# A change to a kernel

A Trainium2 kernel in raw Bass. Each change is traced through the code before it is run; then its result is given, and at the end why.

## The inputs

From the reference program:

~~~python
kernel_name = 'mk_audio_tower_d1_tok_audfeat2048_r4_64c16b'
~~~

The reference program's inputs, by name, type and shape:

~~~text
x: float32 [64, 96, 512]
L0_attn_Wq: float32 [2048, 512]
L0_attn_Wk: float32 [512, 512]
L0_attn_Wv: float32 [512, 512]
L0_attn_Wo: float32 [512, 2048]
L0_attn_qn_w: float32 [128]
L0_attn_kn_w: float32 [128]
L0_ffn_w1: float32 [1408, 512]
L0_ffn_w2: float32 [1408, 512]
L0_ffn_w3: float32 [512, 1408]
~~~

## The kernel

This version passes the check below. Parts that the changes do not touch are left out, as marked.

~~~python
import numpy as np
import concourse.bass as bass
from concourse import mybir
from contextlib import ExitStack
FP32 = mybir.dt.float32
F32R = mybir.dt.float32r
F16 = mybir.dt.float16
I32 = mybir.dt.int32
ALU = mybir.AluOpType
ACT = mybir.ActivationFunctionType
AX = mybir.AxisListType
MAX_OP = bass.bass_isa.ReduceOp.max
ADD_OP = bass.bass_isa.ReduceOp.add
B, CH, T = 64, 32, 512
P = 128
GB = P // CH
NG = B // GB
NT = T // P
STEPS = GB * NT
DMA = 16
START = 1
TOK_SCALE = float(np.float32(1.0 / np.sqrt(np.sqrt(32.0)))) ** 2
D = 512
KD = D // P
HEADS, KV, HD = 16, 4, 128
FF = 1408
Q_AT, K_AT, V_AT, O_AT = 0, KD * HEADS * HD, KD * (HEADS + KV) * HD, KD * (HEADS + 2 * KV) * HD
ATTN_W = O_AT + HEADS * D
FFN_W = 3 * KD * FF
ATTN_PARTS = ((Q_AT, K_AT), (K_AT, V_AT), (V_AT, O_AT), (O_AT, ATTN_W))
A_CHUNK, F_CHUNK = 1024, FF
A_CHUNKS, F_CHUNKS = ATTN_W // A_CHUNK, FFN_W // F_CHUNK
LN_EPS, RMS_EPS, GAMMA_EPS = 1e-5, 1e-6, 1e-8
X_SCALE = 2.0 ** 11
class Weights:
    def __init__(self, sb):
        self.attn = sb("attn_slots", [P, (A_CHUNKS + 1) * A_CHUNK])
        self.ffn = sb("ffn_w", [P, FFN_W], F16)
        self.scale = sb("w_scale", [P, 4])
        self.eps_q, self.eps_k = sb("eps_q", [P, 1]), sb("eps_k", [P, 1])
        self.o_unscale = sb("o_unscale", [P, 1])
        self.halves = self.attn[:, :].bitcast(F16)
    def raw(self, c):
        return self.attn[:, (c + 1) * A_CHUNK:(c + 2) * A_CHUNK]
    def half(self, at, n, low):
        c, off = divmod(at, A_CHUNK)
        start = (2 * c + low) * A_CHUNK + off
        return self.halves[:, start:start + n]
    def hi(self, at, n):
        return self.half(at, n, 0)
    def lo(self, at, n):
        return self.half(at, n, 1)
    def ternary(self, c):
        return self.ffn[:, c * F_CHUNK:(c + 1) * F_CHUNK]
LOOK, MAXIMA_AT = 6, 2
def score_ring():
    order = {}
    for period in range(NG + 1):
        rows = [("row", period, k) for k in range(STEPS)] if period < NG else []
        maxima = [("max", period - 1)] if 1 <= period <= NG else []
# ... lines 61 to 67 stand in the diff
        def pb(name):
            return ctx.enter_context(nc.psum_tensor(name, [P, T], FP32))
        def sem(name):
            return ctx.enter_context(nc.semaphore(name))
        NB, NV, NE, NS = 3, 2, 3 * GB, 3
# ... lines 73 to 81 stand in the diff
        max_parts = sb("max_parts", [P, 2, STEPS], F32R)
        max_t = sb("max_t", [2 * STEPS, P])
# ... lines 84 to 92 stand in the diff
        thr_of, nthr_of = sb("w_thr_of", [P, F_CHUNKS]), sb("w_nthr_of", [P, F_CHUNKS])
        S = [pb(f"score_rows{n}") for n in range(NS)]
# ... lines 95 to 112 stand in the diff
        a_scaled, a_hi, a_lo = sem("w_a_scaled"), sem("w_a_hi"), sem("w_a_lo")
        f_below, f_done = sem("w_f_below"), sem("w_f_done")
        ring = score_ring()
# ... lines 116 to 155 stand in the diff
                for part in range(2):
                    row = QP[g % NB][3 * CH + part:3 * CH + part + 1, :, :].bitcast(FP32)
                    sp.dma_start(row, max_t[part * STEPS:(part + 1) * STEPS, :]).then_inc(max_in, DMA)
            def load_attn(c):
                if c >= NA:
# ... lines 161 to 262 stand in the diff
                for u in range(2, STEPS + 2):
                    if u < STEPS:
                        exps(g, u)
# ... lines 266 to 276 stand in the diff
                n = ring["row", g, k]
                dve.wait_ge(s_full, n + 1)
                nc.vector.reduce_max(row_max[:, g % 2, k:k + 1], S[n % NS][:, :], AX.X).then_inc(s_free, 1)
            def split_maxima(g):
                dve.wait_ge(s_free, ring["row", g, STEPS - 1] + 1)
                if g > 0:
                    dve.wait_ge(s_full, ring["max", g - 1] + 1)
                nc.vector.tensor_scalar(max_parts[:, 0, :], row_max[:, g % 2, :], -1.0, None, ALU.mult
                                        ).then_inc(max_split, 1)
                dve.wait_ge(max_split, 2 * g + 1)
                nc.vector.scalar_tensor_tensor(max_parts[:, 1, :], row_max[:, g % 2, :], -1.0,
                                               max_parts[:, 0, :].bitcast(FP32), ALU.mult, ALU.subtract
                                               ).then_inc(max_split, 1)
            def take_transposed(g):
                n = ring["max", g]
                dve.wait_ge(s_full, n + 1)
                if g > 0:
# ... lines 294 to 330 stand in the diff
                                            ).then_inc(folded, 1)
                steps = [0]
                def link(ins):
                    steps[0] += 1
# ... lines 335 to 341 stand in the diff
                link(nc.vector.tensor_scalar(W.scale[:, :], tmp[:, :], 2.0 ** 10, None, ALU.mult))
                link(nc.vector.tensor_tensor(tmp[:, :], W.scale[:, :], W.scale[:, :], ALU.mult))
                link(nc.vector.tensor_scalar(W.eps_q[:, :], tmp[:, 0:1], HD * RMS_EPS * X_SCALE ** 2, None, ALU.mult))
                link(nc.vector.tensor_scalar(W.eps_k[:, :], tmp[:, 1:2], RMS_EPS * X_SCALE ** 2, None, ALU.mult))
                link(nc.vector.tensor_tensor(tmp[:, 0:1], pow2[:, 2:3], pow2[:, 3:4], ALU.mult))
                link(nc.vector.tensor_scalar(W.o_unscale[:, :], tmp[:, 0:1], 2.0 ** -15, None, ALU.mult))
                for m, (lo, hi) in enumerate(ATTN_PARTS):
                    n = (hi - lo) // A_CHUNK
                    last = nc.vector.tensor_copy(scale_of[:, lo // A_CHUNK:hi // A_CHUNK],
                                                 W.scale[:, m:m + 1].to_broadcast([P, n]))
                link(last)
                link(nc.vector.tensor_scalar(tmp[:, 0:3], fsum_all[:, :], 1.0 / (FF * D), GAMMA_EPS, ALU.mult, ALU.add))
                for m in range(3):
                    of = slice(m * KD, (m + 1) * KD)
                    mean = tmp[:, m:m + 1].to_broadcast([P, KD])
# ... lines 357 to 370 stand in the diff
            for k in range(STEPS):
                maximum(0, k)
            split_maxima(0)
            for k in range(EARLY):
                maximum(1, k)
                if k == TAKE:
                    take_transposed(0)
            for g in range(NG):
                if g == MEASURED:
                    scales()
                if g + 1 < NG:
                    for k in range(EARLY, STEPS):
                        maximum(g + 1, k)
                    split_maxima(g + 1)
                for k in range(EARLY):
                    if g + 2 < NG:
# ... lines 387 to 399 stand in the diff
                if n >= NS:
                    pe.wait_ge(s_free, n - NS + 1)
                return S[n % NS]
# ... lines 403 to 409 stand in the diff
            def transpose_maxima(g):
                pe.wait_ge(max_split, 2 * (g + 1))
                bank = enter_ring(ring["max", g])
                nc.tensor.matmul(bank[0:2 * STEPS, 0:P], max_parts[:, :, :].bitcast(FP32), ident[:, :],
                                 start=True, stop=True).then_inc(s_full, 1)
            def cols(g, u):
                n = STEPS * g + u
                i, b = u // GB, u % GB
                if u == 0:
                    pe.wait_ge(max_in, 2 * DMA * (g + 1))
                if n >= 3:
# ... lines 421 to 440 stand in the diff
                if u >= MAX_AT and g + 2 < NG:
                    rows(g + 2, u - MAX_AT)
                if u == MAX_AT + TAKE and g + 1 < NG:
                    transpose_maxima(g + 1)
                if u < STEPS:
# ... lines 446 to 453 stand in the diff
                rows(0, k)
            for k in range(LOOK):
                rows(1, k)
                if k == TAKE:
                    transpose_maxima(0)
            cols(0, 0)
            cols(0, 1)
# ... lines 461 to 466 stand in the diff
BT = P // SEQ
G = HEADS // KV
KF = FF // P
V_SHIFT = 2.0 ** -16
def blocks(nc, W, h1, tables_in, norm_in, mask_in, ident_in, out):
    with ExitStack() as ctx:
        def sb(name, shape, dt=FP32):
            return ctx.enter_context(nc.sbuf_tensor(name, shape, dt))
        def sem(name):
            return ctx.enter_context(nc.semaphore(name))
        PROJ = [ctx.enter_context(nc.psum_tensor(f"proj{n}", [P, D], FP32)) for n in range(2)]
        TR = [ctx.enter_context(nc.psum_tensor(f"transposed{n}", [P, D], FP32)) for n in range(2)]
        FB = [ctx.enter_context(nc.psum_tensor(f"ffn_sum{n}", [P, D], FP32)) for n in range(BT)]
        SCORES = TR[1]
        ffn_w = W.ffn
# ... lines 482 to 509 left out
        rden = sb("row_sums_inv", [P, HEADS])
# ... lines 511 to 519 left out
        const_in, const_set = sem("b_const_in"), sem("b_const_set")
        ln_in, res_in, out_done = sem("b_ln_in"), sem("b_res_in"), sem("b_out_done")
        ln1_var, ln1_rstd, ln1 = sem("b_ln1_var"), sem("b_ln1_rstd"), sem("b_ln1")
        ln2_var, ln2_rstd, ln2 = sem("b_ln2_var"), sem("b_ln2_rstd"), sem("b_ln2")
        xt, x_hi, x_lo = sem("b_xt"), sem("b_x_hi"), sem("b_x_lo")
        proj, squared, ssum, roped_a, roped_b = (sem("b_proj"), sem("b_squared"), sem("b_ssum"), sem("b_roped_a"),
                                                 sem("b_roped_b"))
        added, mean_sq, rms, q_ready, v_out = (sem("b_added"), sem("b_mean_sq"), sem("b_rms"), sem("b_q_ready"),
                                               sem("b_v_out"))
        qkt, qkt_out = sem("b_qkt"), sem("b_qkt_out")
        scored, masked, sub, exped, probs = (sem("b_scored"), sem("b_masked"), sem("b_sub"), sem("b_exped"),
                                             sem("b_probs"))
        soft = sem("b_soft")
        ln1_self, ln2_self = sem("b_ln1_self"), sem("b_ln2_self")
        taken, pt_out, pv, c_hi, c_lo = sem("b_taken"), sem("b_pt_out"), sem("b_pv"), sem("b_c_hi"), sem("b_c_lo")
        o_sum, h2_done = sem("b_o_sum"), sem("b_h2_done")
        xt2, x2_hi, x2_lo = sem("b_xt2"), sem("b_x2_hi"), sem("b_x2_lo")
        f1, tanhed, gated, hid_hi, hid_lo = (sem("b_f1"), sem("b_tanhed"), sem("b_gated"), sem("b_hid_hi"),
                                             sem("b_hid_lo"))
        w3, o_out = sem("b_w3"), sem("b_o_out")
        NPROJ = 2 + KV
        FG = [range(0, 4), range(4, 8), range(8, KF)]
        NF = len(FG)
# ... lines 543 to 553 left out
        def bcast(ap, shape, at):
            return ap.unsqueeze(at).to_broadcast(shape)
# ... lines 556 to 560 left out
        def _(sp):
            sp.dma_start(h_ln[:, :], h1[0:P, :]).then_inc(ln_in, DMA)
            for dst, src in ((tables[:, :, :], tables_in), (norm_w[:, :, :], norm_in), (mask[:, :], mask_in),
                             (ident[:, :], ident_in)):
                sp.dma_start(dst, src).then_inc(const_in, DMA)
            def body(n, attn, ffn):
                if attn and not (isinstance(n, int) and n + 1 >= NTT):
                    sp.wait_ge(ln1, n + 1)
                    sp.dma_start(h_ln[:, :], h1[bass.ds((n + 1) * P, P), :]).then_inc(ln_in, DMA)
                if attn:
                    sp.wait_ge(h2_done, n)
                    sp.dma_start(h_res[:, :], h1[bass.ds(n * P, P), :]).then_inc(res_in, DMA)
                if ffn:
                    sp.wait_ge(o_out, n + START)
                    sp.dma_start(out[bass.ds((n - 1) * P, P), :], o_tile[:, :]).then_inc(out_done, DMA)
            over_tiles(sp, body)
            sp.wait_ge(out_done, DMA * NTT + START)
        @block.gpsimd
        def _(pool):
# ... lines 580 to 582 left out
            def rope_sum(n, c):
                pool.wait_ge(roped_b, 5 * n + c + 1)
                nc.gpsimd.tensor_tensor(rope[:, c, :], ra[c % 2][:, :], rb[c % 2][:, :], ALU.add).then_inc(added, 1)
                pool.wait_ge(mean_sq, 5 * n + c + 1)
                of = slice(G * c, G * c + G)
                nc.gpsimd.tensor_tensor(rr[:, of], ms[:, of], minus_half[:, 0:G], ALU.pow).then_inc(rms, 1)
# ... lines 589 to 591 left out
                nc.gpsimd.tensor_tensor(view, view, bcast(rr[:, of], [P, G, HD], 2), ALU.mult).then_inc(q_ready, 1)
# ... lines 593 to 595 left out
            def body(n, attn, ffn):
                if not attn:
# ... lines 598 to 606 left out
        def _(act):
            def take_x(n):
                act.wait_ge(xt, n + 1)
                nc.scalar.copy(xh[:, :], TR[0][:, :]).then_inc(x_hi, 1)
# ... lines 611 to 615 left out
            def tanh(n, f):
                w = len(FG[f]) * P
                act.wait_ge(f1, 2 * NF * n + 2 * f + 1)
                act.wait_ge(gated, NF * n + f + START)
                nc.scalar.activation(th[:, 0:w], FB[2 * (f % 2)][:, 0:w], ACT.Tanh, scale=0.5 / X_SCALE
                                     ).then_inc(tanhed, 1)
            def hidden_hi(n, f):
                tiles = FG[f]
                act.wait_ge(gated, NF * n + f + 1 + START)
                nc.scalar.mul(hh[:, tiles[0]:tiles[-1] + 1, :].rearrange("p k t -> p (k t)"),
                              hid[:, 0:len(tiles) * P], 2.0 ** -6).then_inc(hid_hi, 1)
            def take_qk(n, c):
                act.wait_ge(qkt, 5 * n + c + 1)
                src = TR[c % 2][:, :]
                if c == 0:
                    nc.scalar.copy(kT[:, :, :].rearrange("p h t -> p (h t)"), src).then_inc(qkt_out, 1)
                else:
                    nc.scalar.copy(qT[:, c - 1, :].rearrange("p (b g t) -> p g b t", g=G, b=BT),
# ... lines 634 to 636 left out
            def body(n, attn, ffn):
                last = isinstance(n, int) and n + 1 >= NTT
                if attn:
                    for c in range(1, KV):
                        square(n, c)
                if ffn:
                    act.wait_ge(xt2, n)
                    nc.scalar.copy(x2h[:, :], TR[1][:, :]).then_inc(x2_hi, 1)
                if attn:
# ... lines 646 to 648 left out
                for f in range(NF):
                    for m in range(2):
                        if ffn and m == 0:
                            tanh(n - 1, f)
                        if attn:
                            for c in TRANSPOSE_AT.get((f, m), []):
                                take_qk(n, c)
                        if attn and (f, m) == (NF - 1, 1):
                            act.wait_ge(sub, n + 1)
                            nc.scalar.activation(pr[:, :, :], sd[:, :, :], ACT.Exp).then_inc(exped, 1)
                        if ffn and m == 1:
                            hidden_hi(n - 1, f)
                if attn:
                    if not last:
                        take_x(n + 1)
                    act.wait_ge(pv, n + 1)
                    for b in range(BT):
                        nc.scalar.copy(context(ch, b), weighed(b)).then_inc(c_hi, 1)
                    if not last:
# ... lines 668 to 670 left out
        def _(dve):
            for start in (o_out, gated, out_done):
                dve.sem_inc(start, START)
            nc.vector.memset(minus_half[:, :], -0.5).then_inc(const_set, 1)
            def ln_stats(n, m, src, var_done, self_sem):
# ... lines 676 to 680 left out
                nc.vector.tensor_scalar(var[:, m, :], mv[:, m, 1:2], LN_EPS, X_SCALE ** -2, ALU.add, ALU.mult
                                        ).then_inc(var_done, 1)
            def ln_apply(n, m, src, dst, rstd_done, done):
                dve.wait_ge(rstd_done, n + 1)
                nc.vector.tensor_scalar(dst, src, mv[:, m, 0:1], rstd[:, m, :], ALU.subtract, ALU.mult
                                        ).then_inc(done, 1)
            def x_low(n):
                dve.wait_ge(x_hi, n + 1)
                nc.vector.tensor_tensor(xl[:, :], TR[0][:, :], xh[:, :], ALU.subtract).then_inc(x_lo, 1)
            def rotate(n, c):
# ... lines 691 to 698 left out
                nc.vector.tensor_tensor(a, y, bcast(tables[:, w, :], [P, G, HD], 1), ALU.mult).then_inc(roped_a, 1)
                nc.vector.tensor_tensor(b[:, :, 0:half], y[:, :, half:HD],
                                        bcast(tables[:, w + 1, 0:half], [P, G, half], 1), ALU.mult
# ... lines 702 to 705 left out
                nc.vector.tensor_reduce(ss[:, G * c:G * c + G], sq[c % 2][:, :].rearrange("p (h d) -> p h d", d=HD),
                                        AX.X, ALU.add).then_inc(ssum, 1)
                dve.wait_ge(ssum, 5 * n + c + 1)
                of = slice(G * c, G * c + G)
# ... lines 710 to 712 left out
                else:
                    nc.vector.tensor_scalar(ms[:, of], ss[:, of], W.eps_q[:, :], None, ALU.add).then_inc(mean_sq, 1)
            def gate(n, f):
                w = len(FG[f]) * P
                dve.wait_ge(tanhed, NF * n + f + 1)
                dve.wait_ge(f1, 2 * NF * n + 2 * f + 2)
                nc.vector.scalar_tensor_tensor(hid[:, 0:w], th[:, 0:w], 1.0, FB[2 * (f % 2) + 1][:, 0:w],
                                               ALU.add, ALU.mult).then_inc(gated, 1)
            def hidden_lo(n, f):
                tiles = FG[f]
                dve.wait_ge(hid_hi, NF * n + f + 1)
# ... lines 724 to 727 left out
                dve.wait_ge(hid_lo, NF * n + f + 1)
            def context_lo(n, b):
                dve.wait_ge(c_hi, BT * n + b + 1)
                nc.vector.tensor_tensor(context(cl, b), weighed(b), context(ch, b), ALU.subtract).then_inc(c_lo, 1)
            dve.wait_ge(ln_in, DMA)
            ln_stats(0, 0, h_ln[:, :], ln1_var, ln1_self)
            dve.wait_ge(const_in, 4 * DMA)
# ... lines 735 to 740 left out
            def body(n, attn, ffn):
                last = isinstance(n, int) and n + 1 >= NTT
# ... lines 743 to 749 left out
                if ffn:
                    dve.wait_ge(x2_hi, n)
                    nc.vector.tensor_tensor(x2l[:, :], TR[1][:, :], x2h[:, :], ALU.subtract).then_inc(x2_lo, 1)
                if attn:
                    rotate(n, KV)
                    if not last:
                        dve.wait_ge(ln_in, DMA * (n + 2))
# ... lines 757 to 762 left out
                def link(ins):
                    step[0] += 1
                    ins.then_inc(soft, 1)
                    dve.wait_ge(soft, 5 * n + step[0])
# ... lines 767 to 771 left out
                if attn:
# ... lines 773 to 775 left out
                    nc.vector.tensor_tensor(sd[:, :, :], sm[:, :, :], bcast(mx[:, :], [P, HEADS, SEQ], 2),
                                            ALU.subtract).then_inc(sub, 1)
# ... lines 778 to 797 left out
                if ffn:
                    dve.wait_ge(w3, n)
                    dve.wait_ge(out_done, DMA * (n - 1) + START)
                    nc.vector.scalar_tensor_tensor(o_tile[:, :], PROJ[1][:, :], 2.0 ** -6, h2[:, :], ALU.mult, ALU.add
                                                   ).then_inc(o_out, 1)
                if attn:
# ... lines 804 to 810 left out
                    dve.wait_ge(res_in, DMA * (n + 1))
                    nc.vector.scalar_tensor_tensor(h2[:, :], PROJ[1][:, :], W.o_unscale[:, :], h_res[:, :], ALU.mult,
                                                   ALU.add).then_inc(h2_done, 1)
# ... lines 814 to 817 left out
        def _(pe):
            pe.wait_ge(const_in, 4 * DMA)
            def transpose(dst, src, last_sem):
                for k in range(KD):
                    t = nc.tensor.transpose(dst[:, k * P:(k + 1) * P], src[:, k * P:(k + 1) * P], ident[:, :])
                t.then_inc(last_sem, 1)
            def split_products(dst, pairs, done):
# ... lines 825 to 828 left out
                t.then_inc(done, 1)
            def project(n, c):
# ... lines 831 to 844 left out
                for k in range(KD):
                    at = (K_AT + k * KV * HD if c == 0 else V_AT + k * KV * HD if c == NPROJ - 1
# ... lines 847 to 858 left out
            def gate_products(n, f, m):
# ... lines 860 to 864 left out
                if f == 2:
                    pe.wait_ge(gated, NF * n + 1 + START)
                for j, t in enumerate(FG[f]):
                    for k in range(KD):
                        at = (m * KD + k) * FF + t * P
                        w = ffn_w[:, at:at + P]
                        dst = FB[2 * (f % 2) + m][:, j * P:(j + 1) * P]
# ... lines 872 to 889 left out
            def down_products(n, tiles):
# ... lines 891 to 896 left out
                for k in tiles:
                    if k == 0 or k in (FG[1][0], FG[2][0]):
                        f = [g[0] for g in FG].index(k)
                        pe.wait_ge(hid_hi, NF * n + f + 1)
                        pe.wait_ge(hid_lo, NF * n + f + 1)
                    at = 2 * KD * FF + k * D
# ... lines 903 to 907 left out
            def weigh_values(n, ffn):
                pe.wait_ge(v_out, n + 1)
                pe.wait_ge(pt_out, n + 1)
                if ffn:
                    pe.wait_ge(gated, NF * n + START)
                for h in range(KV):
                    for b in range(BT):
                        of = slice(b * SEQ, (b + 1) * SEQ)
# ... lines 916 to 918 left out
            def output_products(n, ffn):
                if ffn:
                    pe.wait_ge(o_out, n + START)
                for k in range(HEADS):
# ... lines 923 to 925 left out
                    at = O_AT + k * D
# ... lines 927 to 934 left out
            def body(n, attn, ffn):
                last = isinstance(n, int) and n + 1 >= NTT
# ... lines 937 to 966 left out
def program(nc, qk, vt, w_attn, w_ffn, tables, norm_w, mask, ident, out):
    h1 = nc.dram_tensor("h1_rows", (TOK, D), FP32, kind="Internal").ap()
    with ExitStack() as ctx:
        W = Weights(lambda name, shape, dt=FP32: ctx.enter_context(nc.sbuf_tensor(name, shape, dt)))
# ... lines 971 to 982 left out
    return rotary.astype(np.float32), mask, np.eye(P, dtype=np.float32)
def _tiled(w):
    return w.reshape(-1, P, w.shape[1]).transpose(1, 0, 2).reshape(P, -1)
def kernel(**inputs):
# ... lines 987 to 991 left out
    qk = a["x"][:, :2 * CH].reshape(NG, GB, 2, CH, T)
# ... lines 993 to 997 left out
        "w_attn": np.concatenate([_tiled(a[f"L0_attn_{n}"].T) for n in ("Wq", "Wk", "Wv", "Wo")], axis=1),
        "w_ffn": np.concatenate([_tiled(a[f"L0_ffn_{n}"].T) for n in ("w1", "w2", "w3")], axis=1),
# ... lines 1000 to 1012 left out
~~~

## The check

Each version is built for the chip and then run in the instruction-level simulator with its race detector on. The run must end, and the outputs must be finite and agree with the reference within bounds. A version can fail by a data race, a semaphore race, a deadlock, NaN or inf, wrong values, a read of memory that it has not written, or a refusal by the build. The simulator fills memory that was never written with NaN and refuses most reads of bytes that still belong to an earlier tile.

## Change 1, to the kernel above

~~~diff
--- before.py
+++ after.py
@@ -61,7 +61,10 @@
         for entry in rows[:MAXIMA_AT] + maxima + rows[MAXIMA_AT:]:
             order[entry] = len(order)
     return order
-def token_attention(nc, qk, vt, h1, ident_in, W, w_attn, w_ffn):
+def shares(counts):
+    ends = [sum(counts[:n + 1]) for n in range(len(counts))]
+    return [range(end - count, end) for count, end in zip(counts, ends)]
+def token_attention(nc, qk_raw, vt, h1, ident_in, W, w_attn, w_ffn):
     with ExitStack() as ctx:
         def sb(name, shape, dt=FP32):
             return ctx.enter_context(nc.sbuf_tensor(name, shape, dt))
@@ -73,9 +76,9 @@
         QP = [sb(f"q_parts{n}", [P, GB, T], F32R) for n in range(NB)]
         KP = [sb(f"k_parts{n}", [P, GB, T], F32R) for n in range(NB)]
         VT = [sb(f"v_t{n}", [P, NT, P]) for n in range(NV)]
-        raw = sb("qk_raw", [P, 2, T])
-        high, low = sb("qk_high", [P, 2, T], F32R), sb("qk_low", [P, 2, T], F32R)
+        qk = sb("qk_split", [P, 4, T])
         E = sb("exps", [P, NE, T])
+        SUM = sb("exp_sums", [P, GB, T])
         ident = sb("tok_ident", [P, P])
         ones = sb("tok_ones", [P, CH])
         row_max = sb("row_max", [P, 2, STEPS])
@@ -84,9 +87,9 @@
         den_t = sb("tok_den_t", [P, STEPS, CH])
         rden = sb("tok_rden", [P, STEPS])
         out = sb("tok_out_sum", [P, T])
-        raw_f = [sb(f"raw_ffn{n}", [P, F_CHUNK]) for n in range(2)]
-        amax, fsum = sb("w_amax", [P, A_CHUNKS]), sb("w_fsum", [P, F_CHUNKS])
-        amax4, amax_all = sb("w_amax4", [P, 4]), sb("w_amax_all", [P, 4])
+        raw_f = sb("raw_ffn", [P, F_CHUNK])
+        bound, fsum = sb("w_bound", [P, A_CHUNKS]), sb("w_fsum", [P, F_CHUNKS])
+        bound4, bound_all = sb("w_bound4", [P, 4]), sb("w_bound_all", [P, 4])
         fsum3, fsum_all = sb("w_fsum3", [P, 3]), sb("w_fsum_all", [P, 3])
         tmp, pow2 = sb("w_tmp", [P, 4]), sb("w_pow2", [P, 4])
         scale_of = sb("w_scale_of", [P, A_CHUNKS])
@@ -95,18 +98,21 @@
         ST = [pb(f"score_cols{n}") for n in range(3)]
         OUT = pb("tok_out")
         DEN = pb("tok_den")
-        NA = 8
+        NA, NF = 8, 6
         ident_in_sem = sem("t_ident_in")
         const_set = sem("t_const_set")
-        qk_in, stacked = sem("t_qk_in"), sem("t_stacked")
+        qk_in = [sem(f"t_qk_in{n}") for n in range(2)]
+        stacked = [sem(f"t_stacked{n}") for n in range(2)]
         v_in = [sem(f"t_v_in{n}") for n in range(NV)]
         hi_done, lo_done = sem("t_hi_done"), sem("t_lo_done")
         s_full, s_free, max_split = sem("t_s_full"), sem("t_s_free"), sem("t_max_split")
         max_in = sem("t_max_in")
-        st_done, exp_done, pv_done = sem("t_st_done"), sem("t_exp_done"), sem("t_pv_done")
+        st_done, exp_done = sem("t_st_done"), sem("t_exp_done")
+        summed, out_done, den_done = sem("t_summed"), sem("t_out_done"), sem("t_den_done")
         den_turned, inverted, inverse_out = sem("t_den_turned"), sem("t_inverted"), sem("t_inverse_out")
         h_done, h_out = sem("t_h_done"), sem("t_h_out")
         a_in = [sem(f"w_a_in{n}") for n in range(NA)]
+        fm_in = [sem(f"w_fm_in{n}") for n in range(NF)]
         f_in = [sem(f"w_f_in{n}") for n in range(2)]
         a_stat, f_stat = sem("w_a_stat"), sem("w_f_stat")
         folded, reduced, chain = sem("w_folded"), sem("w_reduced"), sem("w_chain")
@@ -116,40 +122,66 @@
         COPIES = 6 * DMA
         MAX_AT = 2 + STEPS - LOOK
         TAKE = 1
-        VALUES_AT = [7, 9, 10, 11, 13, 15, 16, 17]
-        SPLIT_AT = 14
         EARLY = 14
-        MEASURE_AT, CONVERT_AT = [12, 16], [11, 16]
-        MEASURED = 6
+        MEASURED = 8
         SCALED = 14
-        A_MEASURED = [range(4 * g, 4 * g + 4) if g < A_CHUNKS // 4 else () for g in range(NG)]
-        F_MEASURED = [range(2 * g, 2 * g + 2) if g < MEASURED else () for g in range(NG)]
-        A_CONVERTED = [range(2 * (g - MEASURED), 2 * (g - MEASURED) + 2) if g >= MEASURED else () for g in range(NG)]
-        F_CONVERTED = [()] * MEASURED + [(0,), (1,), (2,), (3,), (4,), (5,), (6, 7), (8, 9), (10,), (11,)]
+        SPLIT_AT = 13
+        A_MEASURE_AT, F_MEASURE_AT, CONVERT_AT = (3, 8, 12), (5, 15), (3, 12, 16)
+        A_MEASURED = shares([2, 3] * 4 + [0] * 8)
+        F_MEASURED = shares([2, 1] * 4 + [0] * 8)
+        A_CONVERTED = shares([0] * 9 + [2, 3, 3, 3, 3, 3, 3])
+        F_CONVERTED = shares([0] * 8 + [1] * 6 + [3, 3])
+        BEFORE_TAIL = 6
+        DEPTH = [2] * 8 + [1] * 6 + [2] * 2
+        SUMS_BEFORE = [sum(GB * d for d in DEPTH[:g]) for g in range(NG + 1)]
+        DENS_BEFORE = [sum(NT - d for d in DEPTH[:g]) for g in range(NG + 1)]
+        OUT_AT = {8: 0, 10: 1, 13: 2, 17: 3}
+        DEN_AT = {1: {12: None, 15: 2, 18: 3}, 2: {15: None, 18: 3}}
         block = ctx.enter_context(nc.Block())
+        def staged(g):
+            return E[:, NE - 4:NE, :] if g == 1 else qk[:, :, :]
+        def split_raw(g):
+            return staged(g)[:, 0:2, :]
+        def split_high(g):
+            return staged(g)[:, 2:4, :].bitcast(F32R)
+        def split_low(g):
+            return staged(g)[:, 0:2, :].bitcast(F32R)
+        def copies(g):
+            return COPIES * (g // 2 + 1)
+        def ffn_stage(c):
+            return W.ffn[:, :].bitcast(FP32)[:, (c % NF) * F_CHUNK:(c % NF + 1) * F_CHUNK]
+        def ffn_raw(c):
+            in_tail = c >= BEFORE_TAIL and (c - BEFORE_TAIL) % 2 == 0
+            return qk[:, :, :].rearrange("p s t -> p (s t)")[:, 0:F_CHUNK] if in_tail else raw_f[:, :]
+        def ffn_raw_in(c):
+            if c < BEFORE_TAIL:
+                return f_in[0], DMA * (c + 1)
+            t = c - BEFORE_TAIL
+            return (f_in[1], DMA * (t // 2 + 1)) if t % 2 == 0 else (f_in[0], DMA * (BEFORE_TAIL + t // 2 + 1))
         @block.sync
         def _(sp):
             def load_qk(g):
-                if g > 0:
-                    sp.wait_ge(lo_done, g)
-                sp.dma_start(raw[:, :, :], qk[g, :, :, :]).then_inc(qk_in, DMA)
+                if g == 2:
+                    sp.wait_ge(stacked[0], copies(0))
+                elif g > 2:
+                    sp.wait_ge(stacked[(g - 1) % 2], copies(g - 1))
+                sp.dma_start(split_raw(g), qk_raw[g, :, :, :]).then_inc(qk_in[g % 2], DMA)
             def stack(g):
-                p = g % NB
+                p, done = g % NB, stacked[g % 2]
                 if g >= NB:
                     sp.wait_ge(st_done, STEPS * (g - NB + 1))
                 sp.wait_ge(hi_done, g + 1)
-                for dst, which in ((QP[p], 0), (KP[p], 1)):
-                    for r in (0, 1 if which == 0 else 2):
-                        sp.dma_start(dst[r:3 * CH:3, :, :].bitcast(FP32), high[:, which, :].bitcast(FP32)
-                                     ).then_inc(stacked, DMA)
+                high, low = split_high(g).bitcast(FP32), split_low(g).bitcast(FP32)
+                sp.dma_start(QP[p][0:3 * CH:3, :, :].bitcast(FP32), high[:, 0, :]).then_inc(done, DMA)
+                sp.dma_start(KP[p][0:3 * CH:3, :, :].bitcast(FP32), high[:, 1, :]).then_inc(done, DMA)
+                sp.dma_start(QP[p][1:3 * CH:3, :, :].bitcast(FP32), high[:, 0, :]).then_inc(done, DMA)
+                sp.dma_start(KP[p][2:3 * CH:3, :, :].bitcast(FP32), high[:, 1, :]).then_inc(done, DMA)
                 sp.wait_ge(lo_done, g + 1)
-                sp.dma_start(QP[p][2:3 * CH:3, :, :].bitcast(FP32), low[:, 0, :].bitcast(FP32)
-                             ).then_inc(stacked, DMA)
-                sp.dma_start(KP[p][1:3 * CH:3, :, :].bitcast(FP32), low[:, 1, :].bitcast(FP32)
-                             ).then_inc(stacked, DMA)
+                sp.dma_start(QP[p][2:3 * CH:3, :, :].bitcast(FP32), low[:, 0, :]).then_inc(done, DMA)
+                sp.dma_start(KP[p][1:3 * CH:3, :, :].bitcast(FP32), low[:, 1, :]).then_inc(done, DMA)
             def load_v(g):
                 if g >= NV:
-                    sp.wait_ge(pv_done, NT * (g - NV + 1))
+                    sp.wait_ge(out_done, NT * (g - NV + 1))
                 sp.dma_start(VT[g % NV][:, :, :].rearrange("p i n -> p (i n)"), vt[g, :, :]).then_inc(v_in[g % NV], DMA)
             def store_max(g):
                 sp.wait_ge(s_free, ring["max", g] + 1)
@@ -161,102 +193,145 @@
                     sp.wait_ge(a_stat, c - NA + 1)
                 sp.dma_start(W.raw(c), w_attn[:, c * A_CHUNK:(c + 1) * A_CHUNK]).then_inc(a_in[c % NA], DMA)
             def measure_ffn(c):
-                if c >= 2:
-                    sp.wait_ge(f_stat, c - 1)
-                sp.dma_start(raw_f[c % 2][:, :], w_ffn[:, c * F_CHUNK:(c + 1) * F_CHUNK]).then_inc(f_in[c % 2], DMA)
+                if c >= NF:
+                    sp.wait_ge(f_stat, c - NF + 1)
+                sp.dma_start(ffn_stage(c), w_ffn[:, c * F_CHUNK:(c + 1) * F_CHUNK]).then_inc(fm_in[c % NF], DMA)
             def convert_ffn(c):
-                if c < 2:
-                    sp.wait_ge(f_stat, F_CHUNKS)
-                else:
+                if c == BEFORE_TAIL:
+                    sp.wait_ge(stacked[(NG - 1) % 2], copies(NG - 1))
+                elif c == BEFORE_TAIL + 1:
+                    sp.wait_ge(f_done, BEFORE_TAIL)
+                elif c > BEFORE_TAIL:
                     sp.wait_ge(f_done, c - 1)
-                sp.dma_start(raw_f[c % 2][:, :], w_ffn[:, c * F_CHUNK:(c + 1) * F_CHUNK]).then_inc(f_in[c % 2], DMA)
+                elif c > 0:
+                    sp.wait_ge(f_done, c)
+                sp.dma_start(ffn_raw(c), w_ffn[:, c * F_CHUNK:(c + 1) * F_CHUNK]).then_inc(ffn_raw_in(c)[0], DMA)
             def store_h(g):
                 sp.wait_ge(h_done, g + 1)
                 sp.dma_start(h1[g * P:(g + 1) * P, :], out[:, :]).then_inc(h_out, DMA)
             load_qk(0)
+            load_qk(1)
             sp.dma_start(ident[:, :], ident_in).then_inc(ident_in_sem, DMA)
+            stack(0)
+            load_qk(2)
+            stack(1)
             load_v(0)
-            stack(0)
-            load_qk(1)
             load_v(1)
-            stack(1)
-            load_qk(2)
+            for c in A_MEASURED[0]:
+                load_attn(c)
+            for c in F_MEASURED[0]:
+                measure_ffn(c)
             store_max(0)
             for g in range(NG):
                 if g + 2 < NG:
                     stack(g + 2)
+                if 0 < g and g + 1 < NG:
+                    load_v(g + 1)
+                for c in A_MEASURED[g + 1] if g + 1 < NG else ():
+                    load_attn(c)
+                for c in F_MEASURED[g + 1] if g + 1 < NG else ():
+                    measure_ffn(c)
+                early = F_CONVERTED[g] if g < NG - 2 else F_CONVERTED[g][:2] if g == NG - 2 else ()
+                for c in early:
+                    convert_ffn(c)
                 if g + 3 < NG:
                     load_qk(g + 3)
-                if 0 < g and g + 1 < NG:
-                    load_v(g + 1)
-                for c in F_MEASURED[g]:
-                    measure_ffn(c)
-                for c in F_CONVERTED[g]:
-                    convert_ffn(c)
-                for c in A_MEASURED[g]:
-                    load_attn(c)
                 if g > 0:
                     store_h(g - 1)
                 if g + 1 < NG:
                     store_max(g + 1)
+                for c in F_CONVERTED[g][len(early):]:
+                    convert_ffn(c)
             store_h(NG - 1)
             sp.wait_ge(h_out, NG * DMA)
         @block.gpsimd
         def _(pool):
-            def split_low(g):
+            def lower(g):
                 pool.wait_ge(hi_done, g + 1)
-                nc.gpsimd.tensor_tensor(low[:, :, :], raw[:, :, :], high[:, :, :].bitcast(FP32), ALU.subtract
+                nc.gpsimd.tensor_tensor(split_low(g), split_raw(g), split_high(g).bitcast(FP32), ALU.subtract
                                         ).then_inc(lo_done, 1)
-            def scale_attn(c):
-                pool.wait_ge(chain, SCALED)
-                nc.gpsimd.tensor_scalar(W.raw(c), W.raw(c), scale_of[:, c:c + 1], None, ALU.mult).then_inc(a_scaled, 1)
+            def sum_pair(g, b):
+                pool.wait_ge(exp_done, STEPS * g + GB + b + 1)
+                if g > 0 and b == 0:
+                    pool.wait_ge(den_done, DENS_BEFORE[g - 1] + 1)
+                first = (STEPS * g + b) % NE
+                second = (STEPS * g + GB + b) % NE
+                nc.gpsimd.tensor_tensor(SUM[:, b, :], E[:, first, :], E[:, second, :], ALU.add).then_inc(summed, 1)
+            def sum_third(g, b):
+                pool.wait_ge(exp_done, STEPS * g + 2 * GB + b + 1)
+                pool.wait_ge(summed, SUMS_BEFORE[g] + b + 1)
+                third = (STEPS * g + 2 * GB + b) % NE
+                nc.gpsimd.tensor_tensor(SUM[:, b, :], SUM[:, b, :], E[:, third, :], ALU.add).then_inc(summed, 1)
             def attn_low(c):
                 pool.wait_ge(a_hi, c + 1)
+                pool.wait_ge(a_scaled, c + 1)
                 nc.gpsimd.tensor_tensor(W.lo(c * A_CHUNK, A_CHUNK), W.raw(c), W.hi(c * A_CHUNK, A_CHUNK), ALU.subtract
                                         ).then_inc(a_lo, 1)
             def reduce_partitions():
                 pool.wait_ge(folded, 4 + 3)
-                nc.gpsimd.partition_all_reduce(amax_all[:, :], amax4[:, :], P, MAX_OP).then_inc(reduced, 1)
+                nc.gpsimd.partition_all_reduce(bound_all[:, :], bound4[:, :], P, MAX_OP).then_inc(reduced, 1)
                 pool.wait_ge(reduced, 1)
                 nc.gpsimd.partition_all_reduce(fsum_all[:, :], fsum3[:, :], P, ADD_OP).then_inc(reduced, 1)
                 pool.wait_ge(reduced, 2)
             for g in range(3):
-                split_low(g)
+                lower(g)
             for g in range(NG):
+                for c in A_CONVERTED[g][:1]:
+                    attn_low(c)
+                for b in range(GB):
+                    sum_pair(g, b)
+                if DEPTH[g] == 2:
+                    for b in range(GB):
+                        sum_third(g, b)
                 if g == MEASURED:
                     reduce_partitions()
-                for c in A_CONVERTED[g]:
-                    scale_attn(c)
-                for c in A_CONVERTED[g][:1]:
+                for c in A_CONVERTED[g][1:2]:
                     attn_low(c)
                 if g + 3 < NG:
-                    split_low(g + 3)
-                for c in A_CONVERTED[g][1:]:
+                    lower(g + 3)
+                for c in A_CONVERTED[g][2:]:
                     attn_low(c)
         @block.scalar
         def _(act):
-            def split_high(g):
-                act.wait_ge(qk_in, DMA * (g + 1))
-                if g > 0:
-                    act.wait_ge(stacked, COPIES * g)
-                nc.scalar.copy(high[:, :, :], raw[:, :, :]).then_inc(hi_done, 1)
+            def raise_(g):
+                act.wait_ge(qk_in[g % 2], DMA * (g // 2 + 1))
+                if g == 2:
+                    act.wait_ge(stacked[0], copies(0))
+                elif g > 2:
+                    act.wait_ge(stacked[(g - 1) % 2], copies(g - 1))
+                nc.scalar.copy(split_high(g), split_raw(g)).then_inc(hi_done, 1)
             def exps(g, u):
-                act.wait_ge(st_done, STEPS * g + u + 1)
-                if u % GB == 0 and NT * g + u // GB >= 3:
-                    act.wait_ge(pv_done, NT * g + u // GB - 2)
-                nc.scalar.activation(E[:, (STEPS * g + u) % NE, :], ST[(STEPS * g + u) % 3][:, :], ACT.Exp,
-                                     scale=TOK_SCALE).then_inc(exp_done, 1)
-            def measure_ffn(c):
-                act.wait_ge(f_in[c % 2], DMA * (c // 2 + 1))
-                nc.scalar.activation(W.ternary(c), raw_f[c % 2][:, :], ACT.Abs, accum_out=fsum[:, c:c + 1]
+                n = STEPS * g + u
+                act.wait_ge(st_done, n + 1)
+                if n >= NE:
+                    was, i = divmod(n - NE, STEPS)
+                    i, b = divmod(i, GB)
+                    if b == 0:
+                        act.wait_ge(out_done, NT * was + i + 1)
+                    if i <= DEPTH[was]:
+                        act.wait_ge(summed, SUMS_BEFORE[was] + GB * max(i - 1, 0) + b + 1)
+                    elif b == 0:
+                        act.wait_ge(den_done, DENS_BEFORE[was] + i - DEPTH[was] + 1)
+                if n == NE - 4:
+                    act.wait_ge(stacked[1], copies(1))
+                nc.scalar.activation(E[:, n % NE, :], ST[n % 3][:, :], ACT.Exp, scale=TOK_SCALE).then_inc(exp_done, 1)
+            def bound_attn(c):
+                act.wait_ge(a_in[c % NA], DMA * (c // NA + 1))
+                nc.scalar.activation(W.attn[:, 0:A_CHUNK], W.raw(c), ACT.Abs, accum_out=bound[:, c:c + 1]
+                                     ).then_inc(a_stat, 1)
+            def sum_ffn(c):
+                act.wait_ge(fm_in[c % NF], DMA * (c // NF + 1))
+                nc.scalar.activation(ffn_stage(c), ffn_stage(c), ACT.Abs, accum_out=fsum[:, c:c + 1]
                                      ).then_inc(f_stat, 1)
             def attn_high(c):
-                act.wait_ge(a_scaled, c + 1)
+                act.wait_ge(chain, SCALED)
                 if c > 0:
                     act.wait_ge(a_lo, c)
-                nc.scalar.copy(W.hi(c * A_CHUNK, A_CHUNK), W.raw(c)).then_inc(a_hi, 1)
+                scale = scale_of[:, c:c + 1]
+                nc.scalar.activation(W.hi(c * A_CHUNK, A_CHUNK), W.raw(c), ACT.Copy, scale=scale).then_inc(a_hi, 1)
+                nc.scalar.activation(W.raw(c), W.raw(c), ACT.Copy, scale=scale).then_inc(a_scaled, 1)
             for g in range(3):
-                split_high(g)
+                raise_(g)
             exps(0, 0)
             exps(0, 1)
             for g in range(NG):
@@ -266,11 +341,12 @@
                     elif g + 1 < NG:
                         exps(g + 1, u - STEPS)
                     if u == SPLIT_AT and g + 3 < NG:
-                        split_high(g + 3)
-                    if u in MEASURE_AT and F_MEASURED[g]:
-                        measure_ffn(F_MEASURED[g][MEASURE_AT.index(u)])
-                    if u in CONVERT_AT and A_CONVERTED[g]:
-                        attn_high(A_CONVERTED[g][CONVERT_AT.index(u)])
+                        raise_(g + 3)
+                    for at, chunks, what in ((A_MEASURE_AT, A_MEASURED[g], bound_attn),
+                                             (F_MEASURE_AT, F_MEASURED[g], sum_ffn),
+                                             (CONVERT_AT, A_CONVERTED[g], attn_high)):
+                        if u in at and at.index(u) < len(chunks):
+                            what(chunks[at.index(u)])
         @block.vector
         def _(dve):
             def maximum(g, k):
@@ -294,37 +370,35 @@
                     dve.wait_ge(max_in, 2 * DMA * g)
                 nc.vector.tensor_copy(max_t[:, :], S[n % NS][0:2 * STEPS, 0:P]).then_inc(s_free, 1)
             def turn_sums(g):
-                dve.wait_ge(pv_done, NT * (g + 1))
+                dve.wait_ge(den_done, DENS_BEFORE[g + 1])
                 nc.vector.transpose(den_t[:, :, :].rearrange("p k c -> p (k c)"), DEN[:, :]).then_inc(den_turned, 1)
             def invert(g):
                 dve.wait_ge(den_turned, g + 1)
                 nc.vector.reciprocal(rden[:, :], den_t[:, :, 0]).then_inc(inverted, 1)
                 dve.wait_ge(inverted, g + 1)
-                nc.vector.transpose(den_t[:, :, :].rearrange("p k c -> p (k c)"), rden[:, :].unsqueeze(2).to_broadcast([P, STEPS, CH])
-                                    ).then_inc(inverse_out, 1)
+                nc.vector.transpose(den_t[:, :, :].rearrange("p k c -> p (k c)"),
+                                    rden[:, :].unsqueeze(2).to_broadcast([P, STEPS, CH])).then_inc(inverse_out, 1)
             def finish(g):
                 dve.wait_ge(inverse_out, g + 1)
+                dve.wait_ge(out_done, NT * (g + 1))
                 if g > 0:
                     dve.wait_ge(h_out, DMA * g)
-                nc.vector.tensor_tensor(out[:, :], OUT[:, :],
-                                        den_t[:, :, :].rearrange("p k c -> p (k c)"), ALU.mult).then_inc(h_done, 1)
-            def largest(c):
-                dve.wait_ge(a_in[c % NA], DMA * (c // NA + 1))
-                nc.vector.tensor_reduce(amax[:, c:c + 1], W.raw(c), AX.X, ALU.max, apply_absolute_value=True
-                                        ).then_inc(a_stat, 1)
+                nc.vector.tensor_tensor(out[:, :], OUT[:, :], den_t[:, :, :].rearrange("p k c -> p (k c)"), ALU.mult
+                                        ).then_inc(h_done, 1)
             def below(c):
-                dve.wait_ge(f_in[c % 2], DMA * (F_CHUNKS // 2 + c // 2 + 1))
-                nc.vector.tensor_scalar(W.ternary(c), raw_f[c % 2][:, :], nthr_of[:, c:c + 1], None, ALU.is_lt
+                done, count = ffn_raw_in(c)
+                dve.wait_ge(done, count)
+                nc.vector.tensor_scalar(W.ternary(c), ffn_raw(c), nthr_of[:, c:c + 1], None, ALU.is_lt
                                         ).then_inc(f_below, 1)
             def above(c):
                 dve.wait_ge(f_below, c + 1)
-                nc.vector.scalar_tensor_tensor(W.ternary(c), raw_f[c % 2][:, :], thr_of[:, c:c + 1], W.ternary(c),
+                nc.vector.scalar_tensor_tensor(W.ternary(c), ffn_raw(c), thr_of[:, c:c + 1], W.ternary(c),
                                                ALU.is_gt, ALU.subtract).then_inc(f_done, 1)
             def scales():
                 dve.wait_ge(a_stat, A_CHUNKS)
                 dve.wait_ge(f_stat, F_CHUNKS)
                 for m, (lo, hi) in enumerate(ATTN_PARTS):
-                    nc.vector.tensor_reduce(amax4[:, m:m + 1], amax[:, lo // A_CHUNK:hi // A_CHUNK], AX.X, ALU.max
+                    nc.vector.tensor_reduce(bound4[:, m:m + 1], bound[:, lo // A_CHUNK:hi // A_CHUNK], AX.X, ALU.max
                                             ).then_inc(folded, 1)
                 for m in range(3):
                     nc.vector.tensor_reduce(fsum3[:, m:m + 1], fsum[:, m * KD:(m + 1) * KD], AX.X, ALU.add
@@ -335,7 +409,7 @@
                     ins.then_inc(chain, 1)
                     dve.wait_ge(chain, steps[0])
                 dve.wait_ge(reduced, 2)
-                link(nc.vector.tensor_scalar(tmp[:, :], amax_all[:, :], 1e-30, None, ALU.max))
+                link(nc.vector.tensor_scalar(tmp[:, :], bound_all[:, :], 1e-30, None, ALU.max))
                 link(nc.vector.tensor_scalar(pow2[:, :].bitcast(I32), tmp[:, :].bitcast(I32), 0x7f800000, None,
                                              ALU.bitwise_and))
                 link(nc.vector.reciprocal(tmp[:, :], pow2[:, :]))
@@ -357,14 +431,6 @@
                     link(nc.vector.tensor_scalar(thr_of[:, of], mean, 0.5, None, ALU.mult))
                     last = nc.vector.tensor_scalar(nthr_of[:, of], mean, -0.5, None, ALU.mult)
                 link(last)
-            def weights(g, k):
-                if k in (1, 5, 9, 13) and A_MEASURED[g]:
-                    largest(A_MEASURED[g][k // 4])
-                for n, c in enumerate(F_CONVERTED[g]):
-                    if k == (3, 10)[n]:
-                        below(c)
-                    if k == (5, 12)[n]:
-                        above(c)
             nc.vector.memset(ones[:, :], 1.0).then_inc(const_set, 1)
             for n in range(NB):
                 nc.vector.memset(KP[n][3 * CH:3 * CH + 2, :, :].bitcast(FP32), 1.0).then_inc(const_set, 1)
@@ -387,13 +453,22 @@
                         maximum(g + 2, k)
                     if k == TAKE and g + 1 < NG:
                         take_transposed(g + 1)
-                    weights(g, k)
-                    if k == 7:
+                    for c in F_CONVERTED[g] if k == 3 and g < NG - 2 else ():
+                        below(c)
+                    for c in F_CONVERTED[g] if k == 5 and g < NG - 2 else ():
+                        above(c)
+                    for c in F_CONVERTED[g][:2] if k == 5 and g == NG - 2 else ():
+                        below(c)
+                        above(c)
+                    if k == 8:
                         turn_sums(g)
-                    if k == 8:
+                    if k == 9:
                         invert(g)
-                    if k == 9:
+                    if k == 10:
                         finish(g)
+                for c in F_CONVERTED[g][2:] if g == NG - 2 else F_CONVERTED[g] if g == NG - 1 else ():
+                    below(c)
+                    above(c)
         @block.tensor
         def _(pe):
             def enter_ring(n):
@@ -403,7 +478,7 @@
             def rows(g, k):
                 b, t = k // NT, k % NT
                 if k == 0:
-                    pe.wait_ge(stacked, COPIES * (g + 1))
+                    pe.wait_ge(stacked[g % 2], copies(g))
                 bank = enter_ring(ring["row", g, k])
                 nc.tensor.matmul(bank[:, :], QP[g % NB][0:3 * CH, b, t * P:(t + 1) * P], KP[g % NB][0:3 * CH, b, :],
                                  start=True, stop=True).then_inc(s_full, 1)
@@ -421,20 +496,28 @@
                     pe.wait_ge(exp_done, n - 2)
                 nc.tensor.matmul(ST[n % 3][:, :], KP[g % NB][0:3 * CH + 2, b, i * P:(i + 1) * P],
                                  QP[g % NB][0:3 * CH + 2, b, :], start=True, stop=True).then_inc(st_done, 1)
-            def values(g, i, sums):
-                if i == 0 and sums and g > 0:
-                    pe.wait_ge(den_turned, g)
-                if i == 0 and not sums:
+            def weigh(g, i):
+                if i == 0:
                     if g > 0:
                         pe.wait_ge(h_done, g)
                     pe.wait_ge(v_in[g % NV], DMA * (g // NV + 1))
                 pe.wait_ge(exp_done, STEPS * g + GB * (i + 1))
                 for b in range(GB):
-                    into, by = (DEN, ones[:, :]) if sums else (OUT, VT[g % NV][:, i, b * CH:(b + 1) * CH])
-                    last = nc.tensor.matmul(into[b * CH:(b + 1) * CH, :], by, E[:, (STEPS * g + GB * i + b) % NE, :],
-                                            start=(i == 0), stop=(i == NT - 1))
-                if sums:
-                    last.then_inc(pv_done, 1)
+                    last = nc.tensor.matmul(OUT[b * CH:(b + 1) * CH, :], VT[g % NV][:, i, b * CH:(b + 1) * CH],
+                                            E[:, (STEPS * g + GB * i + b) % NE, :], start=(i == 0), stop=(i == NT - 1))
+                last.then_inc(out_done, 1)
+            def total(g, i):
+                if i is None:
+                    if g > 0:
+                        pe.wait_ge(den_turned, g)
+                    pe.wait_ge(summed, SUMS_BEFORE[g + 1])
+                else:
+                    pe.wait_ge(exp_done, STEPS * g + GB * (i + 1))
+                for b in range(GB):
+                    of = SUM[:, b, :] if i is None else E[:, (STEPS * g + GB * i + b) % NE, :]
+                    last = nc.tensor.matmul(DEN[b * CH:(b + 1) * CH, :], ones[:, :], of, start=(i is None),
+                                            stop=(i == NT - 1))
+                last.then_inc(den_done, 1)
             def step(g, u):
                 if u < MAX_AT and g + 1 < NG:
                     rows(g + 1, u - 2 + LOOK)
@@ -446,8 +529,12 @@
                     cols(g, u)
                 elif g + 1 < NG:
                     cols(g + 1, u - STEPS)
-                if u in VALUES_AT:
-                    values(g, *divmod(VALUES_AT.index(u), 2))
+                if u in OUT_AT:
+                    weigh(g, OUT_AT[u])
+                if u in DEN_AT[DEPTH[g]]:
+                    total(g, DEN_AT[DEPTH[g]][u])
+                if g > 0 and u + STEPS in DEN_AT[DEPTH[g - 1]]:
+                    total(g - 1, DEN_AT[DEPTH[g - 1]][u + STEPS])
             pe.wait_ge(ident_in_sem, DMA)
             pe.wait_ge(const_set, 1 + NB)
             for k in range(STEPS):
@@ -461,6 +548,7 @@
             for g in range(NG):
                 for u in range(2, STEPS + 2):
                     step(g, u)
+            total(NG - 1, NT - 1)
 TOK = 64 * 32
 NTT = TOK // P
 SEQ = 32
~~~

### Trace

1. The hunks, in order.
- `shares` is added and `qk` becomes `qk_raw`.
- raw, high and low merge into `qk_split`. `SUM` is added, `raw_f` becomes one buffer, and amax becomes `bound`.
- `qk_in` and `stacked` split by parity. `pv_done` gives way to `summed`, `out_done` and `den_done`, and `fm_in[6]` is new.
- Schedule tables and helpers: group 1 is staged in `E[:, 8:12]`, and FFN raw chunks in `W.ffn`, `raw_f` or `qk`.
- SP: loads and stacks are reordered.
- Pool: `sum_pair` and `sum_third` are added, `scale_attn` is removed.
- ACT: new `exps` waits, `bound_attn`, in-place `sum_ffn`, and `attn_high` with two activations.
- DVE: `largest` and `weights` go, and the inversion moves to k = 8, 9, 10.
- PE: `values` splits into `weigh` and `total`, with a trailing `total(NG - 1, NT - 1)`.

2. Space per partition. The split buffers go from 12288 to 8192 bytes, `SUM` adds 8192 and `raw_f` gives back 5632. The net is -1536. `W.ffn` has 16896 F16 elements, which is 8448 fp32 or exactly six stages of 1408. The `qk` view has 2048 elements, and 1408 are taken. PSUM stays at 3+3+1+1 = 8 banks.

3. Tables. ATTN_W = 12288+8192 = 20480, so 20 chunks. `[2,3]*4` is 20 and `[2]+[3]*6` is 20. For the FFN, `[2,1]*4` is 12 and 6+3+3 is 12. Each of these tables has 16 entries. `at.index(u) < len(chunks)` never drops a chunk, since at most 3 attention or 2 FFN measurements fall in one group.

4. Staging. Does low destroy a raw that is still needed? `lower` writes over `split_raw` after `hi_done`, so ACT has read it, and the subtraction is elementwise in place. `load_qk(2)` waits `stacked[0]` ≥ 96, all six copies of group 0. `load_qk(3)` waits `stacked[0]` ≥ 192. `raise_(g)` repeats the wait before overwriting high. In the middle, `load_qk(9)` waits `stacked[0]` ≥ 480, five even groups, which is right.

5. Group 1 sits in E slots 8..11. The first exponential there is n = 8, and `if n == NE - 4` waits `stacked[1]` ≥ 96. Could group 3 supply part of that? Its copies need `hi_done` ≥ 4, from `raise_(3)` at ACT u = 13, after that wait in ACT's program. No. For later groups the load of g+1 waits for all copies of g, so no increment of g+2 can fill g's count.

6. E reuse. For n = 12: was 0, i 0, b 0, so `out_done` ≥ 1 and `summed` ≥ 1. For n = 20: i = 2, depth 2, `out_done` ≥ 3 and `summed` ≥ 5, the first `sum_third`. For n = 24: i = 3, `out_done` ≥ 4 and `den_done` ≥ 2. For depth 1, i = 2 wants the second `den_done` (None, then 2) and i = 3 the third. Every reader is counted. When b is not 0, the `out_done` wait at b = 0, and for i beyond the depth the `den_done` wait there, have already covered PE's reads of that i.

7. SUM and DEN. `sum_pair(g, 0)` waits `DENS_BEFORE[g - 1] + 1`, which is `total(g-1, None)`, the sole reader of SUM on PE. `sum_third` waits for its own pair. `total` starts at None, then adds 3 (depth 2) or 2 and 3 (depth 1). Entry 18 falls at u = 2 of the next group, and the last one is the trailing call. DEN's start waits `den_turned`, and each b writes its own quadrant.
Does `turn_sums(g)` overwrite `den_t` while `finish(g-1)` reads it? `total(g, 3)` follows `weigh(g, 0)` on PE, which waited `h_done` ≥ g. MATMULs complete in program order by the Trainium skill (TensorE: Matmul & The Clock Gate), so this closes. `finish` has its own wait on `out_done` before reading OUT.

8. Deadlock, ordinary group. ACT (g,12) needs `weigh(g,0)` at PE u = 8, which needs `finish(g-1)` at DVE k = 10. That needs rows(g+1,10), issued at PE (g,6). `turn_sums(g-1)` at k = 8 needs `total(g-1,3)` at (g,2). All go forward. Pool group g takes the first `attn_low` (ACT u = 3), the sums, the second (u = 12), `lower` (u = 13), then the third (u = 16), matching ACT's order. ACT's u = 12 exponential needs only a pair sum, issued before the second `attn_low`.

9. Deadlock, SP. `load_attn(8)` needs `a_stat` ≥ 1 at SP g = 2, from ACT g = 0. Chunk 19 at g = 6 needs 12, reached by ACT g = 4. `measure_ffn(11)` needs `f_stat` ≥ 6, reached by g = 3. `scales` at DVE g = 8 needs 20 and 12, finished by ACT g = 7. `reduce_partitions` follows the pair sums of group 8, needing exps(8,7). DVE has by then served rows up to (9,13), at PE (8,9), so those exponentials can run.

10. FFN conversion. c = 0 goes to unused `raw_f`; c = 1..5 wait `f_done` ≥ c. c = 6 goes to `qk` after `stacked[1]` ≥ 768, all of group 15. c = 7 goes to `raw_f` after `f_done` ≥ 6, with `f_in[0]` = 112. c = 8 goes to `qk` after 7, with `f_in[1]` = 32. c = 11 waits 10, with `f_in[0]` = 16*9 = 144. Chunks 6 and 7 are consumed at DVE g = 14, k = 5; chunk 8 is issued after `store_max(15)`, whose `take_transposed` is at k = 1. No cycle. `W.ternary(c)` overwrites stages only after `f_stat` ≥ 12.

11. Attention split. `hi(c)` lies on `raw(c-1)`, guarded by `a_lo` ≥ c. Hi is written from unscaled raw with the scale, then raw is scaled in place. The second activation writes what the first reads, on one engine, at equal positions and with no wait between them, so it likely trails the reads. `attn_low` waits both semaphores. An activation takes scale as a `[P,1]` pointer by the Trainium skill (ScalarE: Activation LUTs). `chain` ≥ 14 includes link 10, which wrote `scale_of`.

12. Is a sum a usable bound? It is at least the largest magnitude, so nothing overflows. A row sum of 1024 weights is about 800 sigma against 5 for the maximum, so scaled weights become of order 1 instead of hundreds. An F16 hi plus lo near 1 leaves about 1e-7. `eps_q`, `eps_k` and `o_unscale` all derive from the same powers, so scales cancel. Scaled V becomes about 1 and stays well represented.

13. `bound_attn` dumps every Abs output into `W.attn[:, 0:A_CHUNK]`. Raw starts one slot later, and nobody reads the dump. Successive dumps are writes by ACT alone, in FIFO order, and the `exps` between them wait `st_done`. Whether a detector objects to a same-engine write after write is not stated; no value depends on it. `attn_high(0)` writes there after `chain`, hence after all `a_stat`. `sum_ffn` in place is covered by `f_stat` before the stage is reloaded.

14. No fault was found. The riskiest new access is exps(0,8) over group 1's staged low part, closed by `act.wait_ge(stacked[1], copies(1))`. Residual doubt lies with the repeated dump writes and the smaller weight scale. The forecast is a pass.

Verdict before the run: it passes the check (chance of passing: 82 in 100).

### Result

The version passed the check. It also gave the right result on a Trainium2 chip.

## Why change 1 passed

A near version deadlocked:

~~~text
DeadlockException: Deadlock detected!
simulate(): machine quiescent with 19 timeline(s) still parked — deadlock:
  core 0 I-1274: parked on SemWait { wait: SyncWait { sync_type: semaphore, id: 144, ant_name: Some("w_chain"), wait_mode: sem_ge_imm, wait_value: Some(14), wait_reg: None }, receive_overhead_ns: 8 }
  core 0 I-2199: parked on SemWait { wait: SyncWait { sync_type: semaphore, id: 110, ant_name: Some("t_s_full"), wait_mode: sem_ge_imm, wait_value: Some(166), wait_reg: None }, receive_overhead_ns: 7 }
[cut]
~~~

From that version to this one:

~~~diff
--- before.py
+++ after.py
@@ -130,8 +130,8 @@
         A_MEASURED = shares([2, 3] * 4 + [0] * 8)
         F_MEASURED = shares([2, 1] * 4 + [0] * 8)
-        A_CONVERTED = shares([0] * 8 + [2, 2, 2, 2, 3, 3, 3, 3])
+        A_CONVERTED = shares([0] * 9 + [2, 3, 3, 3, 3, 3, 3])
         F_CONVERTED = shares([0] * 8 + [1] * 6 + [3, 3])
         BEFORE_TAIL = 6
-        DEPTH = [2] * 8 + [1] * 5 + [2] * 3
+        DEPTH = [2] * 8 + [1] * 6 + [2] * 2
         SUMS_BEFORE = [sum(GB * d for d in DEPTH[:g]) for g in range(NG + 1)]
         DENS_BEFORE = [sum(NT - d for d in DEPTH[:g]) for g in range(NG + 1)]
@@ -277,6 +277,4 @@
                 lower(g)
             for g in range(NG):
-                if g == MEASURED:
-                    reduce_partitions()
                 for c in A_CONVERTED[g][:1]:
                     attn_low(c)
@@ -286,4 +284,6 @@
                     for b in range(GB):
                         sum_third(g, b)
+                if g == MEASURED:
+                    reduce_partitions()
                 for c in A_CONVERTED[g][1:2]:
                     attn_low(c)
~~~

The schedule could most easily have closed on itself in group 8. `attn_high` makes ACT wait for `chain` ≥ 14, and DVE produces that count in `scales()` at the top of g = 8. First DVE must finish g = 7, including `maximum(9, 12)` and `maximum(9, 13)`. PE issues those rows at (8,8) and (8,9). To get there it must pass `cols(8, 7)` and `cols(8, 8)`, which need exps(8,4) and exps(8,5).

`A_CONVERTED = shares([0] * 9 + [2, 3, 3, 3, 3, 3, 3])` leaves group 8 without a conversion. ACT therefore runs those exponentials before any `chain` wait.

The near version had `[0] * 8`, so `attn_high(0)` came at (8,3), after `exp_done` = 132. `cols(8, 7)` needs 133, so rows(9,12) was never issued. Its ring index is 16 + 8·17 + 13 = 165, which matches the parked wait on `t_s_full` ≥ 166. In the code only `maximum(9, 12)` waits for that count. The other printed wait is `w_chain` ≥ 14. DVE is parked before `scales()`, so this is ACT's wait in `attn_high(0)`.

The rule comes from the code: an in-order engine must not wait on a result whose producer needs that engine's later instructions. The message shows two waits of the cycle, ACT's and DVE's; PE's part comes from the code.

The trace in hindsight. The forecast was right. Step 9 came nearest to deciding it: it placed `scales` after rows (9,13), issued at PE (8,9), and concluded "those exponentials can run". It omitted the reason, that `A_CONVERTED[8]` is empty and ACT meets no `chain` wait in group 8. Step 8 treated an ordinary group, where `chain` is already complete, so the real risk was closed only in part.

Step 12 rested on a guess about the weight distribution. The result settles that doubt for these inputs, and also settles that the detector accepts the repeated dump writes of step 13, ordered here by the waits in the `exps` between them.

To carry over. When a change moves weight conversion onto the engine that also feeds the attention pipeline, trace the first group in which it waits on the scale chain. Count how far ahead the chain's producer must already have read, and which later exponentials that needs.
